# A change to a kernel

A Trainium2 kernel in raw Bass. Each change is traced through the code before it is run; then its result is given, and at the end why.

## The inputs

From the reference program:

~~~python
kernel_name = 'mk_early_fusion_d1_tok_img768_r4_66c0dc'
~~~

The reference program's inputs, by name, type and shape:

~~~text
x: float32 [16, 3, 128, 128]
txt: float32 [16, 32, 192]
L0_tok_conv_w: float32 [192, 3, 16, 16]
L0_tok_conv_b: float32 [192]
L0_tok_wq: float32 [192, 192]
L0_tok_bq: float32 [192]
L0_tok_wk: float32 [192, 192]
L0_tok_bk: float32 [192]
L0_tok_wv: float32 [192, 192]
L0_tok_bv: float32 [192]
L0_tok_wo: float32 [192, 192]
L0_tok_bo: float32 [192]
L0_attn_W_in: float32 [192, 768]
L0_attn_conv_w: float32 [4, 1, 384]
L0_attn_conv_b: float32 [384]
L0_attn_W_x: float32 [384, 80]
L0_attn_W_dt: float32 [48, 384]
L0_attn_b_dt: float32 [384]
L0_attn_A_log: float32 [384, 16]
L0_attn_D_param: float32 [384]
L0_attn_W_out: float32 [384, 192]
L0_ffn_w_in: float32 [1024, 192]
L0_ffn_g_in: float32 [192]
L0_ffn_w_out: float32 [192, 512]
L0_ffn_g_out: float32 [512]
~~~

## The kernel

This version passes the check below. Parts that the changes do not touch are left out, as marked.

~~~python
from contextlib import ExitStack
import math
import concourse.bass as bass
from concourse import mybir
F32 = mybir.dt.float32
BF16 = mybir.dt.bfloat16
ALU = mybir.AluOpType
ACT = mybir.ActivationFunctionType
AX = mybir.AxisListType
NB, NP, NT = 16, 64, 32
L = NP + NT
D = 192
F = 96
# ... lines 14 to 16 left out
PAIRS = NB // 2
GP = 512
DI, CT = 384, 3
NS = 16
RANK = 48
HB = NB // 2
HT = HB * L
FH = 512
KW = 4
MAGIC = 12582912.0
SMALL_T = 2.0 ** -8
# ... lines 28 to 38 stand in the diff
           ("x", 2), ("dt", 2), ("x", 3), ("dt", 3))
B_COUNT = {"turn": 2, "in": 6, "x": 2, "dt": 3}
B_FIRST = {w: sum(B_COUNT[v[0]] for v in B_ORDER[:i]) for i, w in enumerate(B_ORDER)}
B_ALL = 4 * sum(B_COUNT.values())
# ... lines 43 to 52 stand in the diff
        sems = {}
        def sem(name):
            if name not in sems:
                sems[name] = ctx.enter_context(nc.semaphore(name))
            return sems[name]
        CST = sb("cst_sb", [128, 262])
        ident, half_ident, headmask = CST[:, 0:128], CST[:, 128:256], CST[0:F, 256:262]
        v128 = sb("v128", [128, 69])
        convw = v128[:, 0:12].rearrange("p (m k) -> p m k", k=KW)
        convb, bdt, dpar = v128[:, 12:15], v128[:, 15:18], v128[:, 18:21]
# ... lines 63 to 68 stand in the diff
        diagD = sb("diagD", [128, CT, 128])
        v96 = sb("v96", [F, 8])
        w_in_sb = sb("w_in_sb", [F, 2, 2 * DI])
        w_xd_sb = sb("w_xd_sb", [128, CT, RANK])
        w_xbc_sb = sb("w_xbc_sb", [128, CT, 2 * NS])
        w_dt_sb = sb("w_dt_sb", [RANK, DI])
        w_out_sb = sb("w_out_sb", [128, CT, D])
        f_in_q = sb("f_in_q", [F, 2, 2 * FH], BF16)
        f_out_q = sb("f_out_q", [128, 4, D], BF16)
        g_in_bc = sb("g_in_bc", [F, D])
        g_out_bc = sb("g_out_bc", [F, FH])
        bo_bc = sb("bo_bc", [NP, D])
        ones = sb("ones", [128, 128])
        wsum = sb("wsum", [128, 2])
# ... lines 83 to 89 stand in the diff
        def carve(n, lanes=128, at=None):
            if at is not None:
                used[0] = at
            a = used[0]
            used[0] += n
            assert used[0] <= BIG, used[0]
            return big[0:lanes, a:a + n]
# ... lines 97 to 103 stand in the diff
        later = [group(GROUP0 + 2 * GROUP), group(2 * GROUP)]
        du = [group(GROUP0 + 3 * GROUP), group(3 * GROUP)]
        sres = [group(GATES), group(GATES + GROUP)]
        qT = carve(2048, F, at=0).rearrange("p (h m t) -> p h m t", h=2, m=2)
        kT = carve(2048, F).rearrange("p (h m t) -> p h m t", h=2, m=2)
        kbd = carve(2 * 2 * HPT * 128, F).rearrange("p (s m j t) -> p s m j t", s=2, m=2, j=HPT)
        prob = carve(2 * 768).rearrange("p (s c) -> p s c", s=2)
        pT = carve(2 * 768).rearrange("p (s g q) -> p s g q", s=2, g=6)
        vbd = carve(NB * 6 * 34).rearrange("p (b g c) -> p b g c", b=NB, g=6)
        ao = carve(2 * D).rearrange("p (s c) -> p s c", s=2)
        aoT = carve(256, F).rearrange("p (m t) -> p m t", m=2)
        smax = carve(2 * HEADS).rearrange("p (s c) -> p s c", s=2)
        rden = carve(2 * HEADS).rearrange("p (s c) -> p s c", s=2)
        wA = carve(4 * 2 * D, F).rearrange("p (w m n) -> p w m n", w=4, m=2)
        wq_sb, wk_sb, wv_sb, wo_sb = (wA[:, i] for i in range(4))
        f_in_raw = carve(2048, F)
        f_out_raw = carve(768)
        tT = carve(2048, F, at=GATES).rearrange("p (h m t) -> p h m t", h=2, m=2)
        f_tmp = carve(2048)
        xs = [carve(KT * GP, at=GROUP0 + i * KT * GP).rearrange("p (k t) -> p k t", k=KT) for i in range(2)]
        cw_sb = carve(KT * D).rearrange("p (k n) -> p k n", k=KT)
        def b_scratch(at):
            xn = carve(QB * D, L, at=at).rearrange("p (b c) -> p b c", b=QB)
            xnT = carve(2 * QT, F).rearrange("p (m t) -> p m t", m=2)
            xd = carve(QT, RANK)
            return xn, xnT, xd
        B_SIZE = QB * D + 3 * QT
        B_AT = [b_scratch(GATES - B_SIZE * (q + 1)) for q in range(4)]
        PRE_AT = GATES - 4 * B_SIZE
        pres = [carve(CT * QT, at=PRE_AT - CT * QT * (q + 1)).rearrange("p (m t) -> p m t", m=CT) for q in range(2)]
        late = sb("late", [128, 2, (CT + 1) * QT])
        pres += [late[:, i, 0:CT * QT].rearrange("p (m t) -> p m t", m=CT) for i in range(2)]
        B_AT[2:] = [(*B_AT[a][0:2], late[0:RANK, i, CT * QT:(CT + 1) * QT]) for i, a in enumerate((2, 0))]
        def part(groups, q, m=slice(0, CT)):
            return groups[q // 2][:, m, QT * (q % 2):QT * (q % 2) + QT]
        bcs = sb("bcs", [2 * NS, QT])
        bst = sb("bst", [L, QB, 6])
# ... lines 141 to 149 stand in the diff
        st = carve(4 * 20 * QB, L).rearrange("p (s k b) -> p s k b", s=4, k=20)
        dst = carve(4 * QB * 6, L).rearrange("p (s b c) -> p s b c", s=4, b=QB)
        dmv = carve(4 * QB * 2, L).rearrange("p (s b c) -> p s b c", s=4, b=QB)
        qTb = carve(4 * QB * D // 2, F).bitcast(BF16).rearrange("p (s b m t) -> p s b m t", s=4, b=QB, m=2)
        sq = carve(2 * FH // 2, L, at=RINGS).bitcast(BF16).rearrange("p (s c) -> p s c", s=2)
        y2T = carve(2 * 4 * L // 2).bitcast(BF16).rearrange("p (s g t) -> p s g t", s=2, g=4)
        yq = carve(2 * FH, L).rearrange("p (s c) -> p s c", s=2)
# ... lines 157 to 173 stand in the diff
            return bank((4, 6)[b % 2])
        FFN_OUT_BANK = bank(7)
        LOADS = {"x1": 1, "cw": 1, "v": 3, "qkv": 3, "wo": 2, "txt": 1, "ffn": 2, "mix": 5, "g": 2}
        block = ctx.enter_context(nc.Block())
        @block.sync
        def _(sp):
            def load(name, dst, src):
                sp.dma_start(dst, src).then_inc(sem("ld_" + name), 16)
# ... lines 182 to 191 left out
            load("wo", bo_bc[:, :], bo.partition_broadcast(NP))
# ... lines 193 to 197 left out
            load("mix", w_xbc_sb[:, :, :], w_xbc)
            load("mix", w_dt_sb[:, :], w_dt)
# ... lines 200 to 218 stand in the diff
                             h[:, QB * q:QB * (q + 1), :]).then_inc(sem("out_stored"), 16)
# ... lines 220 to 229 stand in the diff
                ins.then_inc(sem("pool_chain"), 1)
                pool.wait_ge(sem("pool_chain"), chain[0])
            link(nc.gpsimd.memset(minus_half[:, :], -0.5))
            link(nc.gpsimd.memset(vbd, 0.0))
            link(nc.gpsimd.memset(vbd[0:64, :, :, HD:HD + 1], 1.0))
# ... lines 235 to 237 left out
            for p in range(PAIRS):
# ... lines 239 to 242 left out
                nc.gpsimd.tensor_tensor(
                    kbd[:, p % 2],
                    kT[:, hf, :, c:c + 128].unsqueeze(2).broadcast_to([F, 2, HPT, 128]),
                    headmask.unsqueeze(1).unsqueeze(3).broadcast_to([F, 2, HPT, 128]),
                    ALU.mult).then_inc(sem("kbd_ready"), 1)
# ... lines 248 to 252 left out
            def series(q):
                t = part(later, q)
                pool.wait_ge(sem("tt_ready"), q + 1)
                link(nc.gpsimd.tensor_scalar(part(du, q), t, -0.5, 1.0, ALU.mult, ALU.add))
                nc.gpsimd.tensor_tensor(part(du, q), part(du, q), t, ALU.mult).then_inc(sem("series_ready"), 1)
            def times_u(q):
# ... lines 259 to 291 stand in the diff
            def rstd_in(q):
                v = st[:, q, 2]
                pool.wait_ge(sem("var_ready"), q + 1)
                nc.gpsimd.tensor_tensor(v, v, minus_half[0:L, :], ALU.pow).then_inc(sem("rstd_ready"), 1)
            def gain_in(q):
                pool.wait_ge(sem("ld_g"), 16 * LOADS["g"])
                pool.wait_ge(sem("xn_scaled"), q + 1)
                X = xq[:, q % 2]
                nc.gpsimd.tensor_tensor(X, X, g_in_bc[:, :].unsqueeze(1).broadcast_to([L, QB, D]), ALU.mult
                                        ).then_inc(sem("xg_ready"), 1)
            def gain_out(b):
                pool.wait_ge(sem("sq_done"), b + 1)
                y = yf[:, (b // QB) % 2, b % QB, :]
                nc.gpsimd.tensor_tensor(y, y, g_out_bc[:, :], ALU.mult).then_inc(sem("yg_ready"), 1)
# ... lines 306 to 309 left out
            for q in range(4):
                rsqrt_norm()
# ... lines 312 to 335 stand in the diff
                gain_out(QB * q + 1)
                if q == 0:
# ... lines 338 to 346 left out
        def _(pe):
# ... lines 348 to 350 left out
            for hf in range(2):
                if hf:
                    pe.wait_ge(sem("ld_x1"), 16)
                for m in range(2):
                    for k in range(KT):
                        if hf == 0 and m == 0 and k % 2 == 0:
                            pe.wait_ge(sem("ld_x0_%d" % k), 16)
                        ins = mm(bank(2 * hf + m)[0:F, :], cw_sb[:, k, F * m:F * (m + 1)], xs[hf][:, k, :],
# ... lines 359 to 361 left out
            mm(bank(7)[:, 0:2], ones[:, :], wsum[:, :], True, True).then_inc(sem("wsum_ps"), 1)
            pe.wait_ge(sem("ld_qkv"), 16 * LOADS["qkv"])
            at = 4
            for hf in range(2):
                pe.wait_ge(sem("qkv_sb"), 2 * hf + 2)
                for w in (wq_sb, wk_sb):
                    for m in range(2):
                        if at == 7:
                            pe.wait_ge(sem("wmean_ready"), 1)
                        if at >= 8:
                            pe.wait_ge(sem("qkv_sb"), at - 7)
# ... lines 373 to 455 left out
            def in_proj(q):
# ... lines 457 to 459 left out
                pe.wait_ge(sem("b_left"), B_FIRST["turn", q] + 2)
                for j in range(2 * CT):
                    k = B_FIRST["in", q] + j
# ... lines 463 to 465 left out
                    for m in range(2):
                        ins = mm(b_bank(k)[:, 0:QT], w_in_sb[:, m, 128 * j:128 * j + 128], xnT[:, m, :],
                                 m == 0, m == 1)
                    ins.then_inc(sem("b_ps"), 1)
            def x_proj(q):
                pe.wait_ge(sem("u_ready"), q + 1)
                for k, w, n in ((B_FIRST["x", q], w_xd_sb, RANK), (B_FIRST["x", q] + 1, w_xbc_sb, 2 * NS)):
                    bank_free(k)
                    for m in range(CT):
                        ins = mm(b_bank(k)[0:n, 0:QT], w[:, m, :], part(u, q, m), m == 0, m == CT - 1)
                    ins.then_inc(sem("b_ps"), 1)
            def dt_proj(q):
                pe.wait_ge(sem("b_left"), B_FIRST["x", q] + 1)
                for m in range(CT):
                    k = B_FIRST["dt", q] + m
# ... lines 481 to 503 stand in the diff
                    pe.wait_ge(sem(held[front_of(j)][0]), held[front_of(j)][1])
# ... lines 505 to 511 stand in the diff
                        t = L * ((2 * j + b2) % HB)
                        for m in range(CT):
                            ins = mm(o_[0:L, D * b2:D * b2 + D], sres[q // 2][:, m, t:t + L], w_out_sb[:, m, :],
# ... lines 515 to 524 left out
                    ins.then_inc(sem("q1T_ps"), 1)
            def ffn_in(b):
# ... lines 527 to 533 stand in the diff
                for n in range(2):
                    for m in range(2):
                        ins = mm(bank(g + n)[0:L, :], qTb[:, q, b % QB, m, :],
# ... lines 537 to 575 left out
                    turn_xn(0)
                    in_proj(0)
# ... lines 578 to 603 stand in the diff
            ffn_in(2)
            ffn_in(3)
# ... lines 606 to 609 left out
            for q in range(1, 4):
                for b in range(QB * q + 2, min(QB * q + 6, NB)):
# ... lines 612 to 617 left out
        def _(act):
            chain = [0]
            def link(ins):
                chain[0] += 1
                ins.then_inc(sem("act_chain"), 1)
                act.wait_ge(sem("act_chain"), chain[0])
            act.dma_start(cw_sb, cw).then_inc(sem("ld_cw"), 16)
            act.wait_ge(sem("ld_v"), 16 * LOADS["v"])
            av = Aneg[:, :, :].rearrange("p n m -> p (n m)")
            act.wait_ge(sem("alog_ready"), 1)
            nc.scalar.activation(av, av, ACT.Exp).then_inc(sem("expA"), 1)
            at = 0
            def evac(dst, bias):
                nonlocal at
                act.wait_ge(sem("qkv_ps"), at + 1)
                nc.scalar.activation(dst, bank(at % 8)[0:F, :], ACT.Identity, bias=bias).then_inc(sem("qkv_sb"), 1)
# ... lines 634 to 643 left out
            for hf in range(2):
                for s in range(2):
                    act.wait_ge(sem("qkv_ps"), at + 1)
# ... lines 647 to 653 left out
                    at += 1
            def turned(q):
                for m in range(2):
                    k = B_FIRST["turn", q] + m
                    act.wait_ge(sem("b_ps"), k + 1)
                    nc.scalar.activation(B_AT[q][1][:, m, :], b_bank(k)[0:F, 0:QT], ACT.Copy).then_inc(sem("b_left"), 1)
            def in_proj(q):
                for j in range(CT):
                    k = B_FIRST["in", q] + j
                    act.wait_ge(sem("b_ps"), k + 1)
                    nc.scalar.activation(part(du, q, j), b_bank(k)[:, 0:QT], ACT.Copy)
                    nc.scalar.activation(part(u, q, j), b_bank(k)[:, 0:QT], ACT.Identity, bias=convb[:, j:j + 1],
                                         scale=convw[:, j, KW - 1:KW]).then_inc(sem("b_left"), 1)
                for j in range(CT):
                    k = B_FIRST["in", q] + CT + j
                    act.wait_ge(sem("b_ps"), k + 1)
                    nc.scalar.activation(part(sres, q, j), b_bank(k)[:, 0:QT], ACT.Silu).then_inc(sem("b_left"), 1)
            def silu_u(q):
                act.wait_ge(sem("conv_done"), q + 1)
                nc.scalar.activation(part(u, q), part(u, q), ACT.Silu).then_inc(sem("u_ready"), 1)
            def x_proj(q):
                xd = B_AT[q][2]
                act.wait_ge(sem("b_ps"), B_FIRST["x", q] + 1)
                nc.scalar.activation(xd, b_bank(B_FIRST["x", q])[0:RANK, 0:QT], ACT.Copy).then_inc(sem("b_left"), 1)
                act.wait_ge(sem("b_ps"), B_FIRST["x", q] + 2)
                if q:
                    act.wait_ge(sem("bc_stored"), 32 * q)
# ... lines 681 to 687 stand in the diff
                    k = B_FIRST["dt", q] + m
                    act.wait_ge(sem("b_ps"), k + 1)
                    nc.scalar.activation(pres[q][:, m, :], b_bank(k)[:, 0:QT], ACT.Identity, bias=bdt[:, m:m + 1])
                    nc.scalar.activation(part(later, q, m), b_bank(k)[:, 0:QT], ACT.Abs, bias=bdt[:, m:m + 1]
                                         ).then_inc(sem("b_left"), 1)
                act.wait_ge(sem("b_left"), B_FIRST["dt", q] + 3)
            def logs(q):
# ... lines 695 to 713 stand in the diff
                    act.wait_ge(sem("sq_done"), b - 1)
                nc.scalar.activation(sq[:, b % 2], yf[:, (b // QB) % 2, b % QB, :], ACT.Square,
                                     accum_out=st[:, b // QB, 9, b % QB:b % QB + 1]).then_inc(sem("sq_done"), 1)
            def scale_in(q):
                act.wait_ge(sem("shift_ready"), q + 1)
                for b in range(QB):
                    ins = nc.scalar.activation(xq[:, q % 2, b, :], h[:, QB * q + b, :], ACT.Identity,
                                               bias=st[:, q, 1, b:b + 1], scale=st[:, q, 2, b:b + 1])
                ins.then_inc(sem("xn_scaled"), 1)
            def quant_in(q):
                act.wait_ge(sem("q1_scale"), q + 1)
                for b in range(QB):
                    X = xq[:, q % 2, b, :]
                    ins = nc.scalar.activation(X, X, ACT.Identity, bias=magic[0:L, 0:1], scale=st[:, q, 6, b:b + 1])
                    if b % 2:
                        ins.then_inc(sem("q1_ready"), 1)
            def q1_out(q):
                for j in (2 * q, 2 * q + 1):
                    act.wait_ge(sem("q1T_ps"), j + 1)
                    nc.scalar.activation(
                        qTb[:, q, 2 * (j % 2):2 * (j % 2) + 2].rearrange("p b m t -> p (b m t)"),
                        front_bank(j)[0:F, 0:4 * L], ACT.Identity, bias=magic[0:F, 1:2]).then_inc(sem("q1T_sb"), 1)
            def silu_gate(b):
# ... lines 737 to 739 left out
                nc.scalar.activation(sg[:, b % 2, :], bank(gate_banks(b) + 1)[0:L, :], ACT.Silu,
                                     scale=st[:, b // QB, 8, b % QB:b % QB + 1]).then_inc(sem("sg_ready"), 1)
            def q2_out(b):
# ... lines 743 to 745 left out
                nc.scalar.activation(y2T[:, b % 2].rearrange("p g t -> p (g t)"), q2T_bank(b)[:, 0:4 * L], ACT.Identity,
                                     bias=magic[:, 1:2]).then_inc(sem("q2T_sb"), 1)
# ... lines 748 to 750 left out
            for i in range(PAIRS + 4):
# ... lines 752 to 757 left out
                if 0 <= p < PAIRS:
# ... lines 759 to 761 left out
                    nc.scalar.activation(pT[:, p % 2].rearrange("p g q -> p (g q)"), bank(2, 2)[:, 0:768], ACT.Copy
                                         ).then_inc(sem("pT_sb"), 1)
                p = i - 3
                if 0 <= p < PAIRS:
# ... lines 766 to 768 left out
                    for m in range(2):
                        ins = nc.scalar.activation(aoT[:, m, :], bank(5)[0:F, 128 * m:128 * m + 128], ACT.Identity,
                                                   bias=v96[:, 6 + m:7 + m])
# ... lines 772 to 778 left out
            for q in range(3):
# ... lines 780 to 787 left out
                    dt_proj(q)
                    logs(q)
# ... lines 790 to 816 stand in the diff
                if q == 0:
                    silu_gate(0)
# ... lines 819 to 839 left out
                    quant_in(2)
                    q1_out(2)
# ... lines 842 to 852 stand in the diff
                ins.then_inc(sem("dve_chain"), 1)
                dve.wait_ge(sem("dve_chain"), chain[0])
# ... lines 855 to 860 left out
            V.memset(ones[:, :], 1.0)
            V.memset(guard[:, :], HALF_LN_GUARD)
            V.memset(magic[:, 0:1], MAGIC)
            V.memset(magic[:, 1:2], -MAGIC)
            link(V.memset(keep[:, :], 1.0))
            link(V.memset(keep[:, :].rearrange("p (b l) -> p b l", b=QB)[:, :, L - 1:L], 0.0))
# ... lines 867 to 873 stand in the diff
            V.tensor_reduce(wsum[0:F, 0:1], f_in_raw, AX.X, ALU.add, apply_absolute_value=True)
            V.tensor_reduce(wsum[:, 1:2], f_out_raw, AX.X, ALU.add, apply_absolute_value=True
                            ).then_inc(sem("wsum_ready"), 1)
# ... lines 877 to 882 stand in the diff
                            ).then_inc(sem("wmean_ready"), 1)
            dve.wait_ge(sem("wmean_ready"), 1)
            link(V.reciprocal(wscale[:, :], wmean[:, :]))
            for raw, n, lanes, i, quantized in ((f_in_raw, 2048, F, 0, f_in_q[:, :, :]), (f_out_raw, 768, 128, 1, f_out_q[:, :, :])):
                tmp = f_tmp[0:lanes, 0:n]
                link(V.tensor_scalar(tmp, raw, wscale[0:lanes, i:i + 1], MAGIC, ALU.mult, ALU.add))
                link(V.tensor_scalar(tmp, tmp, MAGIC, -1.0, ALU.subtract, ALU.max))
                link(V.tensor_scalar(quantized.rearrange("p m n -> p (m n)"), tmp, 1.0, None, ALU.min))
            dve.wait_ge(sem("ld_wo"), 16 * LOADS["wo"])
            def softmax_in(p):
                sc = bank(0, 2)[:, :].rearrange("p (m c) -> p m c", m=2)[:, :, 0:HPT * NP].rearrange(
# ... lines 894 to 896 left out
                link(V.tensor_reduce(mx, sc, AX.X, ALU.max))
                if p >= 2:
                    dve.wait_ge(sem("pT_ps"), p - 1)
                V.tensor_tensor(prob[:, p % 2].rearrange("p (m j t) -> p m j t", m=2, j=HPT), sc,
                                mx.unsqueeze(3).broadcast_to([128, 2, HPT, NP]), ALU.subtract
                                ).then_inc(sem("s_read"), 1)
            def softmax_out(p):
                ov = bank(4)[:, 0:HEADS * 17].rearrange("p (h c) -> p h c", c=17)
                dve.wait_ge(sem("o_ps"), p + 1)
                link(V.reciprocal(rden[:, p % 2, :], ov[:, :, HD]))
# ... lines 907 to 911 left out
            def add_bo(p):
                dve.wait_ge(sem("wo_ps"), p + 1)
                V.tensor_tensor(h[0:NP, 2 * p:2 * p + 2, :], bank(6)[0:NP, 0:2 * D].rearrange("p (b c) -> p b c", b=2),
                                bo_bc[:, :].unsqueeze(1).broadcast_to([NP, 2, D]), ALU.add).then_inc(sem("h_sb"), 1)
            def norm(q):
# ... lines 917 to 928 left out
                for b in range(QB):
                    ins = V.tensor_scalar(xn[:, b, :], h[:, QB * q + b, :], rstd[:, b:b + 1], nmr[:, b:b + 1],
                                          ALU.mult, ALU.add)
                ins.then_inc(sem("xn_ready"), 1)
            def conv(q):
                for j in range(CT):
                    dve.wait_ge(sem("b_left"), B_FIRST["in", q] + 1 + j)
                    xi = part(du, q, j).rearrange("p (b l) -> p b l", b=QB)
                    xv = part(u, q, j).rearrange("p (b l) -> p b l", b=QB)
                    for s in range(1, KW):
                        ins = V.scalar_tensor_tensor(xv[:, :, s:L], xi[:, :, 0:L - s], convw[:, j, KW - 1 - s:KW - s],
                                                     xv[:, :, s:L], ALU.mult, ALU.add)
                        if s < KW - 1:
                            link(ins)
                ins.then_inc(sem("conv_done"), 1)
            def softplus(q):
                dl = part(delta, q)
                dve.wait_ge(sem("lg_ready"), q + 1)
                for m in range(CT):
                    ins = V.scalar_tensor_tensor(part(delta, q, m), part(later, q, m), SMALL_T, part(delta, q, m),
                                                 ALU.is_ge, ALU.mult)
                link(ins)
                dve.wait_ge(sem("series_ready"), q + 1)
                link(V.tensor_tensor(dl, part(du, q), dl, ALU.max))
                for m in range(CT):
                    V.scalar_tensor_tensor(part(delta, q, m), pres[q][:, m, :], 0.0, part(delta, q, m), ALU.max, ALU.add
                                           ).then_inc(sem("delta_ready"), 1)
                for m in range(CT):
# ... lines 957 to 996 stand in the diff
                for j in range(2):
                    b = QB * q + 2 * j
                    dve.wait_ge(sem("op_ps"), 2 * q + j + 1)
                    V.tensor_tensor(h[:, b:b + 2, :], front_bank(2 * q + j)[0:L, 0:2 * D].rearrange(
                        "p (b c) -> p b c", b=2), h[:, b:b + 2, :], ALU.add).then_inc(sem("h_mid"), 1)
# ... lines 1002 to 1004 left out
                link(ins)
                for b in range(QB):
                    ins = V.bn_aggr(dmv[:, q, b, :], dst[:, q, b, :])
                link(ins)
                V.tensor_scalar(S[:, 2], dmv[:, q, :, 1], 1.0 + RMS_EPS, RMS_EPS * LN_EPS, ALU.mult, ALU.add
                                ).then_inc(sem("var_ready"), 1)
            def shift_in(q):
                S = st[:, q]
                dve.wait_ge(sem("rstd_ready"), q + 1)
                V.scalar_tensor_tensor(S[:, 1], dmv[:, q, :, 0], -1.0, S[:, 2], ALU.mult, ALU.mult
                                       ).then_inc(sem("shift_ready"), 1)
            def max_in(q):
                S = st[:, q]
                dve.wait_ge(sem("xg_ready"), q + 1)
                link(V.tensor_reduce(S[:, 3], xq[:, q % 2], AX.X, ALU.max, apply_absolute_value=True))
                link(V.tensor_scalar(S[:, 4], S[:, 3], Q_EPS, None, ALU.max))
                link(V.reciprocal(S[:, 5], S[:, 4]))
                V.tensor_scalar(S[:, 8], S[:, 4], wmean[0:L, 0:1], 1.0 / 127.0, ALU.mult, ALU.mult)
                V.tensor_scalar(S[:, 6], S[:, 5], 127.0, None, ALU.mult).then_inc(sem("q1_scale"), 1)
# ... lines 1024 to 1027 left out
            def mean_square(q):
# ... lines 1029 to 1032 left out
                V.tensor_scalar(S[:, 11], S[:, 11], 1.0 / FH, RMS_EPS, ALU.mult, ALU.add).then_inc(sem("msq_ready"), 1)
# ... lines 1034 to 1049 left out
            def quant_out(b):
# ... lines 1051 to 1054 left out
                V.tensor_scalar(yq[:, b % 2, :], yf[:, q % 2, b % QB, :], st[:, q, 15, b % QB:b % QB + 1], MAGIC,
                                ALU.mult, ALU.add).then_inc(sem("q2_ready"), 1)
            def finish(b):
                dve.wait_ge(sem("f2_ps"), b + 1)
                V.scalar_tensor_tensor(h[:, b, :], FFN_OUT_BANK[0:L, 0:D], st[:, b // QB, 16, b % QB:b % QB + 1],
                                       h[:, b, :], ALU.mult, ALU.add).then_inc(sem("h_final"), 1)
# ... lines 1061 to 1073 left out
            conv(1)
            conv(2)
            softplus(0)
# ... lines 1077 to 1104 stand in the diff
                times_up(b + 1)
                if q == 0:
# ... lines 1107 to 1199 left out
~~~

## The check

Each version is built for the chip and then run in the instruction-level simulator with its race detector on. The run must end, and the outputs must be finite and agree with the reference within bounds. A version can fail by a data race, a semaphore race, a deadlock, NaN or inf, wrong values, a read of memory that it has not written, or a refusal by the build. The simulator fills memory that was never written with NaN and refuses most reads of bytes that still belong to an earlier tile.

## Change 1, to the kernel above

~~~diff
--- before.py
+++ after.py
@@ -28,11 +28,14 @@
 LN_EPS, RMS_EPS, Q_EPS = 1e-5, 1e-6, 1e-5
 HALF_LN_GUARD = 0.5 * 12.0 * math.log(10.0)
 A_LOG_TOP = 80.0
-UNITS = 2 * CT
-TURNS = NS // 2
-POOL_C = (False, True, True, False, False, False)
 QB = 4
 QT = QB * L
+NQ = NB // QB
+STEPS = NQ * NS
+RING = 4
+PAIR = 2
+A_LOG_LOW = -80.0
+EDGE_DECAY = 256.0
 B_ORDER = (("turn", 0), ("in", 0), ("turn", 1), ("in", 1),
            ("turn", 2), ("x", 0), ("in", 2), ("dt", 0),
            ("turn", 3), ("x", 1), ("dt", 1), ("in", 3),
@@ -43,10 +46,11 @@
 SCORES0_AT = 2
 NORM_STEPS, IN0_STEP, CONV0_STEP = (7, 9), 8, 11
 GROUP = CT * HT
-BIG = 10 * GROUP + 3 * UNITS * HT
+STEP = CT * QT
+BIG = 10 * GROUP + 3 * RING * STEP
 def early_fusion(nc, x_cols, txt, cw, vec96, wq, wk, wv, wo, bo, vec128, w_in, w_xd, w_xbc, w_dt, w_out,
                  f_in, f_out, g_in, g_out, cst, out):
-    bc_dram = nc.dram_tensor("bc_rows", (2, NS, 2, HT), F32).ap()
+    bc_dram = nc.dram_tensor("bc_rows", (NQ, NS, 2, QT), F32).ap()
     with ExitStack() as ctx:
         def sb(name, shape, dt=F32):
             return ctx.enter_context(nc.sbuf_tensor(name, shape, dt))
@@ -63,6 +67,7 @@
         alog = v128[:, 21:69]
         Aneg = sb("Aneg", [128, NS, CT])
         Ahalf = sb("Ahalf", [128, NS, CT])
+        edge = sb("edge", [128, CT])
         guard = sb("guard", [128, 1])
         magic = sb("magic", [128, 2])
         minus_half = sb("minus_half", [128, QB])
@@ -83,7 +88,7 @@
         wmean = sb("wmean", [128, 2])
         wscale = sb("wscale", [128, 2])
         h = sb("h", [L, NB, D])
-        bc = sb("bc", [128, 2, 2, HT])
+        bc = sb("bc", [128, RING, 2, QT])
         keep = sb("keep", [128, QT])
         big = sb("big", [128, BIG])
         used = [0]
@@ -97,7 +102,7 @@
         def group(at):
             return carve(GROUP, at=at).rearrange("p (m t) -> p m t", m=CT)
         RINGS = 4 * GROUP
-        GATES = RINGS + 3 * UNITS * HT
+        GATES = RINGS + 3 * RING * STEP
         GROUP0 = GATES + 2 * GROUP
         u = [group(GROUP0), group(0)]
         delta = [group(GROUP0 + GROUP), group(GROUP)]
@@ -141,9 +146,8 @@
         bmv = sb("bmv", [L, QB, 2])
         rstd = sb("rstd", [L, QB])
         nmr = sb("nmr", [L, QB])
-        aR = carve(UNITS * HT, at=RINGS).rearrange("p (s b l) -> p s b l", s=UNITS, b=HB)
-        gR = carve(UNITS * HT).rearrange("p (s b l) -> p s b l", s=UNITS, b=HB)
-        vR = carve(UNITS * HT).rearrange("p (s t) -> p s t", s=UNITS)
+        gR = carve(RING * STEP, at=RINGS + RING * STEP).rearrange("p (s m t) -> p s m t", s=RING, m=CT)
+        vR = carve(RING * STEP).rearrange("p (s m t) -> p s m t", s=RING, m=CT)
         xq = carve(2 * QB * D, L, at=GROUP0).rearrange("p (s b c) -> p s b c", s=2, b=QB)
         sg = carve(2 * FH, L).rearrange("p (s c) -> p s c", s=2)
         yf = carve(2 * QB * FH, L).rearrange("p (s b c) -> p s b c", s=2, b=QB)
@@ -157,17 +161,22 @@
         PS = ctx.enter_context(nc.psum_tensor("PS", [128, 8 * 512], F32))
         def bank(i, n=1):
             return PS[:, 512 * i:512 * (i + n)]
-        Y_PIECES = (((0, 512), (512, 768)), ((768, 1024), (1024, 1536)), ((1536, 2048), (2048, 2304)))
+        def y_of(m):
+            return bank(m)[:, 0:QT]
+        y_all = bank(0, CT).rearrange("p (m t) -> p m t", m=CT)[:, :, 0:QT]
+        def state_of(m):
+            return bank(CT + m)[:, 0:QT]
+        pair_states = bank(CT, PAIR).rearrange("p (m t) -> p m t", m=PAIR)[:, :, 0:QT]
         def b_bank(k):
             return bank(b_bank_of(k))
         def b_bank_of(k):
             if k < B_FIRST["turn", 1]:
                 return (7, 0, 1)[k % 3]
-            return k % 8 if k < B_FIRST["x", 2] else 5 + k % 3
+            return k % 8 if k < B_FIRST["x", 2] else 6 + k % 2
         def gate_banks(b):
             return 2 * (b % 2)
         def front_of(j):
-            return 5 + j % 2 if j < HB // 2 else 5
+            return 6 + j % 2 if j < HB - 2 else 5
         def front_bank(j):
             return bank(front_of(j))
         def q2T_bank(b):
@@ -200,19 +209,14 @@
             load("mix", w_out_sb[:, :, :], w_out)
             load("g", g_in_bc[:, :], g_in.partition_broadcast(F))
             load("g", g_out_bc[:, :], g_out.partition_broadcast(F))
-            for hf in range(2):
-                sp.wait_ge(sem("bc_stored"), 64 * (hf + 1))
-                with sp.Fori(0, TURNS) as i:
-                    free = i + hf * TURNS + 1
-                    for s in range(2):
-                        sp.wait_ge(sem("v_ready%d" % (CT * s + CT - 1)), free)
-                        sp.dma_start(bc[:, s, 0, :], bc_dram[hf, i * 2 + s, 0].partition_broadcast(128)
-                                     ).then_inc(sem("b_here%d" % s), 16)
-                    for s in range(2):
-                        for r in range(CT * s, CT * s + CT):
-                            sp.wait_ge(sem("c_done%d" % r), free)
-                        sp.dma_start(bc[:, s, 1, :], bc_dram[hf, i * 2 + s, 1].partition_broadcast(128)
-                                     ).then_inc(sem("c_here%d" % s), 16)
+            for g in range(STEPS):
+                if g % NS == 0:
+                    sp.wait_ge(sem("bc_stored"), 32 * (g // NS + 1))
+                if g >= RING:
+                    sp.wait_ge(sem("pair_c_done"), g - RING + 1)
+                    sp.wait_ge(sem("last_c_done"), g - RING + 1)
+                sp.dma_start(bc[:, g % RING], bc_dram[g // NS, g % NS].partition_broadcast(128)
+                             ).then_inc(sem("bc_here%d" % (g % RING)), 16)
             for q in range(NB // QB):
                 sp.wait_ge(sem("h_final"), QB * (q + 1))
                 sp.dma_start(out[QB * q:QB * (q + 1)].rearrange("b l d -> l b d"),
@@ -220,10 +224,6 @@
             sp.wait_ge(sem("out_stored"), 16 * (NB // QB))
         @block.gpsimd
         def _(pool):
-            for r in range(UNITS):
-                pool.sem_inc(sem("v_ready%d" % r), 1)
-                if POOL_C[r]:
-                    pool.sem_inc(sem("c_done%d" % r), 1)
             chain = [0]
             def link(ins):
                 chain[0] += 1
@@ -259,33 +259,31 @@
                 pool.wait_ge(sem("delta_ready"), CT * (q + 1))
                 nc.gpsimd.tensor_tensor(part(du, q), part(delta, q), part(u, q), ALU.mult).then_inc(sem("du_ready"), 1)
                 pool.wait_ge(sem("du_ready"), q + 1)
-            def turns(hf, first, last):
-                with pool.Fori(first, last) as i:
-                    free = i + hf * TURNS + 1
-                    here = free + 1
-                    def du_b(r):
-                        s, m = r // CT, r % CT
-                        if m == 0:
-                            pool.wait_ge(sem("b_here%d" % s), free * 16)
-                        pool.wait_ge(sem("y_acc%d" % r), free)
-                        nc.gpsimd.tensor_tensor(vR[:, r, :], du[hf][:, m, :], bc[:, s, 0, :],
-                                                ALU.mult).then_inc(sem("v_ready%d" % r), 1)
-                    def times_c(r):
-                        s = r // CT
-                        pool.wait_ge(sem("c_here%d" % s), free * 16)
-                        pool.wait_ge(sem("hg_done%d" % r), here)
-                        nc.gpsimd.tensor_tensor(vR[:, r, :], vR[:, r, :], bc[:, s, 1, :],
-                                                ALU.mult).then_inc(sem("c_done%d" % r), 1)
-                    lead = 4
-                    for r in range(UNITS + lead):
-                        if r < UNITS:
-                            du_b(r)
-                        if r >= lead and POOL_C[r - lead]:
-                            times_c(r - lead)
-                pool.wait_ge(sem("v_ready%d" % (UNITS - 1)), hf * TURNS + last + 1)
-                for r in range(UNITS):
-                    if POOL_C[r]:
-                        pool.wait_ge(sem("c_done%d" % r), hf * TURNS + last + 1)
+            def edges(q):
+                pool.wait_ge(sem("later_ready"), CT * (q + 1))
+                pool.wait_ge(sem("edge_ready"), 1)
+                d = part(delta, q).rearrange("p m (b l) -> p m b l", b=QB)[:, :, :, 0]
+                nc.gpsimd.tensor_tensor(d, ones[:, 0:CT * QB].rearrange("p (m b) -> p m b", m=CT),
+                                        edge[:, :].unsqueeze(2).broadcast_to([128, CT, QB]), ALU.mult
+                                        ).then_inc(sem("edges_in"), 1)
+            def times_b(g):
+                q, r = g // NS, g % RING
+                pool.wait_ge(sem("bc_here%d" % r), 16 * (g // RING + 1))
+                if g >= RING:
+                    pool.wait_ge(sem("y_acc"), g - RING + 1)
+                nc.gpsimd.tensor_tensor(vR[:, r], part(du, q), bc[:, r, 0:1, :].broadcast_to([128, CT, QT]),
+                                        ALU.mult).then_inc(sem("v_ready"), 1)
+            def times_c(g):
+                r = g % RING
+                pool.wait_ge(sem("pair_done"), g + 1)
+                nc.gpsimd.tensor_tensor(vR[:, r, 0:PAIR], vR[:, r, 0:PAIR],
+                                        bc[:, r, 1:2, :].broadcast_to([128, PAIR, QT]), ALU.mult
+                                        ).then_inc(sem("pair_c_done"), 1)
+            def steps(first, last):
+                for g in range(first, last):
+                    if g + 2 < STEPS:
+                        times_b(g + 2)
+                    times_c(g)
             def rsqrt_norm():
                 rsqrt(rstd[:, :])
                 pool.wait_ge(sem("rs_out"), turns_rs[0])
@@ -312,24 +310,32 @@
             for q in range(2):
                 series(q)
                 times_u(q)
+            edges(0)
+            edges(1)
             pool.wait_ge(sem("edges_set"), 1)
             pool.wait_ge(sem("b_left"), B_FIRST["x", 2])
-            turns(0, 0, 4)
+            times_b(0)
+            times_b(1)
+            steps(0, 16)
             series(2)
-            turns(0, 4, 5)
+            steps(16, 20)
             times_u(2)
-            turns(0, 5, 7)
+            steps(20, 22)
+            edges(2)
+            steps(22, 28)
             series(3)
-            turns(0, 7, TURNS)
+            steps(28, 32)
             times_u(3)
-            turns(1, 0, 3)
+            steps(32, 34)
+            edges(3)
+            steps(34, 44)
             rstd_in(0)
-            turns(1, 3, 4)
+            steps(44, 48)
             gain_in(0)
             rstd_in(1)
-            turns(1, 4, 5)
+            steps(48, 52)
             gain_in(1)
-            turns(1, 5, TURNS)
+            steps(52, STEPS)
             rstd_in(2)
             for q in range(4):
                 gain_out(QB * q)
@@ -481,23 +487,24 @@
                     bank_free(k)
                     mm(b_bank(k)[:, 0:QT], w_dt_sb[:, 128 * m:128 * m + 128], B_AT[q][2], True, True
                        ).then_inc(sem("b_ps"), 1)
-            def start_y(hf):
-                if hf:
-                    pe.wait_ge(sem("yg_done"), CT)
+            def start_y(q):
+                if q:
+                    pe.wait_ge(sem("yg_done"), q)
                 for m in range(CT):
-                    for c0, c1 in Y_PIECES[m]:
-                        pe.matmul(PS[:, c0:c1], diagD[:, m, :], u[hf][:, m, c0 - HT * m:c1 - HT * m],
-                                  start=(c0 != HT), stop=False, skip_group_check=True)
-            def turns(hf, first, last):
-                with pe.Fori(first, last) as i:
-                    here = i + hf * TURNS + 2
-                    for r in range(UNITS):
-                        m = r % CT
-                        pe.wait_ge(sem("c_done%d" % r), here)
-                        for c0, c1 in Y_PIECES[m]:
-                            ins = pe.matmul(PS[:, c0:c1], half_ident, vR[:, r, c0 - HT * m:c1 - HT * m],
-                                            start=False, stop=True, skip_group_check=True)
-                        ins.then_inc(sem("y_acc%d" % r), 1)
+                    pe.matmul(y_of(m), diagD[:, m, :], part(u, q, m), start=True, stop=False, skip_group_check=True)
+            def steps(first, last):
+                for g in range(first, last):
+                    r = g % RING
+                    if g % NS == 0:
+                        start_y(g // NS)
+                    for m in range(CT):
+                        if m == 0:
+                            pe.wait_ge(sem("pair_c_done"), g + 1)
+                        if m == PAIR:
+                            pe.wait_ge(sem("last_c_done"), g + 1)
+                        ins = pe.matmul(y_of(m), half_ident, vR[:, r, m], start=False, stop=True,
+                                        skip_group_check=True)
+                    ins.then_inc(sem("y_acc"), 1)
             held = {}
             def front(j, reader):
                 if front_of(j) in held:
@@ -505,7 +512,7 @@
                 held[front_of(j)] = (reader, j + 1)
                 return front_bank(j)
             def out_proj(q):
-                pe.wait_ge(sem("yg_done"), CT * (q // 2) + CT)
+                pe.wait_ge(sem("yg_done"), q + 1)
                 for j in (2 * q, 2 * q + 1):
                     o_ = front(j, "h_mid")
                     for b2 in range(2):
@@ -527,7 +534,7 @@
                 q = b // QB
                 pe.wait_ge(sem("q1T_sb"), b // 2 + 1)
                 if b == 0:
-                    pe.wait_ge(sem("yg_done"), 2 * CT)
+                    pe.wait_ge(sem("yg_done"), NQ)
                 if b >= 2:
                     pe.wait_ge(sem("yf_ready"), b - 1)
                 g = gate_banks(b)
@@ -578,26 +585,22 @@
             for what, q in B_ORDER[2:B_ORDER.index(("dt", 2))]:
                 {"turn": turn_xn, "in": in_proj, "x": x_proj, "dt": dt_proj}[what](q)
             pe.wait_ge(sem("b_left"), B_FIRST["x", 2])
-            for r in range(UNITS):
-                pe.sem_inc(sem("y_acc%d" % r), 1)
-            start_y(0)
+            steps(0, 11)
             dt_proj(2)
-            turns(0, 0, 3)
+            steps(11, 19)
             x_proj(3)
-            turns(0, 3, 5)
+            steps(19, 23)
             dt_proj(3)
-            turns(0, 5, TURNS)
-            start_y(1)
+            steps(23, 36)
             pe.wait_ge(sem("b_left"), B_ALL)
-            turns(1, 0, 1)
             out_proj(0)
-            turns(1, 1, 2)
+            steps(36, 40)
             out_proj(1)
-            turns(1, 2, 6)
+            steps(40, 54)
             turn_q1(0)
-            turns(1, 6, 7)
+            steps(54, 60)
             turn_q1(1)
-            turns(1, 7, TURNS)
+            steps(60, STEPS)
             ffn_in(0)
             ffn_in(1)
             out_proj(2)
@@ -681,7 +684,7 @@
                 nc.scalar.activation(bcs[:, :], b_bank(B_FIRST["x", q] + 1)[0:2 * NS, 0:QT], ACT.Copy).then_inc(sem("b_left"), 1)
                 act.wait_ge(sem("b_left"), B_FIRST["x", q] + 2)
                 for s in range(2):
-                    act.dma_start(bc_dram[q // 2, :, s, QT * (q % 2):QT * (q % 2) + QT],
+                    act.dma_start(bc_dram[q, :, s, :],
                                   bcs[NS * s:NS * (s + 1), :]).then_inc(sem("bc_stored"), 16)
             def dt_proj(q):
                 for m in range(CT):
@@ -695,19 +698,31 @@
                 nc.scalar.activation(part(later, q), part(later, q), ACT.Exp, scale=-1.0).then_inc(sem("tt_ready"), 1)
                 act.wait_ge(sem("tt_ready"), q + 1)
                 nc.scalar.activation(part(delta, q), part(later, q), ACT.Ln, bias=1.0).then_inc(sem("lg_ready"), 1)
-            def turns(hf, first, last):
-                with act.Fori(first, last) as i:
-                    free = i + hf * TURNS + 1
-                    for r in range(UNITS):
-                        s, m = r // CT, r % CT
-                        dl = delta[hf][:, m, :].rearrange("p (b l) -> p b l", b=HB)
-                        lt = later[hf][:, m, :].rearrange("p (b l) -> p b l", b=HB)
-                        act.wait_ge(sem("scan_done%d" % r), free)
-                        nc.scalar.activation(aR[:, r, :, 1:L], dl[:, :, 1:L], ACT.Exp,
-                                             scale=Aneg[:, i * 2 + s, m:m + 1]).then_inc(sem("a_ready%d" % r), 1)
-                        act.wait_ge(sem("hg_done%d" % r), free)
-                        nc.scalar.activation(gR[:, r, :, 0:L - 1], lt[:, :, 1:L], ACT.Tanh, bias=guard[:, :],
-                                             scale=Ahalf[:, i * 2 + s, m:m + 1]).then_inc(sem("g_ready%d" % r), 1)
+            def steps(first, last):
+                for g in range(first, last):
+                    q, n, r = g // NS, g % NS, g % RING
+                    if n == 0:
+                        act.wait_ge(sem("edges_in"), q + 1)
+                        act.wait_ge(sem("later_ready"), CT * (q + 1))
+                    def decay(m):
+                        nc.scalar.activation(state_of(m), part(delta, q, m), ACT.Exp, scale=Aneg[:, n, m:m + 1]
+                                             ).then_inc(sem("a_ready%d" % m), 1)
+                    def guards(m):
+                        lt = part(later, q, m).rearrange("p (b l) -> p b l", b=QB)
+                        return nc.scalar.activation(
+                            gR[:, r, m].rearrange("p (b l) -> p b l", b=QB)[:, :, 0:L - 1], lt[:, :, 1:L], ACT.Tanh,
+                            bias=guard[:, :], scale=Ahalf[:, n, m:m + 1])
+                    if g:
+                        act.wait_ge(sem("pair_done"), g)
+                    for m in range(PAIR):
+                        decay(m)
+                    for m in range(PAIR):
+                        ins = guards(m)
+                    ins.then_inc(sem("g_pair"), 1)
+                    guards(PAIR).then_inc(sem("g_last"), 1)
+                    if g:
+                        act.wait_ge(sem("last_c_done"), g)
+                    decay(PAIR)
             def square(b):
                 act.wait_ge(sem("yf_ready"), b + 1)
                 if b >= 2:
@@ -790,27 +805,25 @@
                 if q == 1:
                     in_proj(3)
             act.wait_ge(sem("edges_set"), 1)
-            turns(0, 0, 3)
+            steps(0, 12)
             silu_u(3)
             dt_proj(2)
             logs(2)
-            turns(0, 3, 5)
+            steps(12, 20)
             x_proj(3)
-            turns(0, 5, 6)
+            steps(20, 24)
             dt_proj(3)
             logs(3)
-            turns(0, 6, TURNS)
-            act.wait_ge(sem("later_ready"), 4 * CT)
-            turns(1, 0, 4)
+            steps(24, 48)
             scale_in(0)
-            turns(1, 4, 5)
+            steps(48, 52)
             scale_in(1)
-            turns(1, 5, 6)
+            steps(52, 56)
             quant_in(0)
-            turns(1, 6, 7)
+            steps(56, 60)
             q1_out(0)
             quant_in(1)
-            turns(1, 7, TURNS)
+            steps(60, STEPS)
             q1_out(1)
             for q in range(4):
                 b = QB * q
@@ -842,11 +855,6 @@
             outs(3)
         @block.vector
         def _(dve):
-            for r in range(UNITS):
-                dve.sem_inc(sem("scan_done%d" % r), 1)
-                dve.sem_inc(sem("hg_done%d" % r), 1)
-                if not POOL_C[r]:
-                    dve.sem_inc(sem("c_done%d" % r), 1)
             chain = [0]
             def link(ins):
                 chain[0] += 1
@@ -867,7 +875,7 @@
             link(V.memset(wsum[:, :], 0.0))
             dve.wait_ge(sem("ld_v"), 16 * LOADS["v"])
             av = Aneg[:, :, :].rearrange("p n m -> p (n m)")
-            V.tensor_scalar(av, alog, A_LOG_TOP, None, ALU.min).then_inc(sem("alog_ready"), 1)
+            V.tensor_scalar(av, alog, A_LOG_TOP, A_LOG_LOW, ALU.min, ALU.max).then_inc(sem("alog_ready"), 1)
             for m in range(CT):
                 V.tensor_scalar(diagD[:, m, :], ident, dpar[:, m:m + 1], None, ALU.mult)
             dve.wait_ge(sem("ld_ffn"), 16 * LOADS["ffn"])
@@ -877,6 +885,9 @@
             dve.wait_ge(sem("expA"), 1)
             link(V.tensor_scalar(av, av, -1.0, None, ALU.mult))
             V.tensor_scalar(Ahalf[:, :, :].rearrange("p n m -> p (n m)"), av, 0.5, None, ALU.mult)
+            link(V.tensor_reduce(edge[:, :], Aneg[:, :, :].rearrange("p n m -> p m n"), AX.X, ALU.max))
+            link(V.reciprocal(edge[:, :], edge[:, :]))
+            V.tensor_scalar(edge[:, :], edge[:, :], -EDGE_DECAY, None, ALU.mult).then_inc(sem("edge_ready"), 1)
             dve.wait_ge(sem("wsum_ps"), 1)
             V.tensor_scalar(wmean[:, 0:1], bank(7)[:, 0:1], 1.0 / (2 * FH * D), Q_EPS, ALU.mult, ALU.max)
             V.tensor_scalar(wmean[:, 1:2], bank(7)[:, 1:2], 1.0 / (FH * D), Q_EPS, ALU.mult, ALU.max
@@ -957,40 +968,44 @@
                     dve.wait_ge(sem("delta_ready"), CT * q + m + 1)
                     V.tensor_tensor_scan(part(later, q, m)[:, ::-1], keep[:, ::-1], part(delta, q, m)[:, ::-1],
                                          0.0, ALU.mult, ALU.add).then_inc(sem("later_ready"), 1)
-            def turns(hf, first, last):
-                with dve.Fori(first, last) as i:
-                    free = i + hf * TURNS + 1
-                    here = free + 1
-                    def scan(r):
-                        v = vR[:, r, :]
-                        dve.wait_ge(sem("a_ready%d" % r), free)
-                        dve.wait_ge(sem("v_ready%d" % r), here)
-                        V.tensor_tensor_scan(v, aR[:, r].rearrange("p b l -> p (b l)"), v, 0.0, ALU.mult, ALU.add
-                                             ).then_inc(sem("scan_done%d" % r), 1)
-                    def guarded(r):
-                        v = vR[:, r, :]
-                        dve.wait_ge(sem("g_ready%d" % r), free)
-                        dve.wait_ge(sem("scan_done%d" % r), here)
-                        V.scalar_tensor_tensor(v, gR[:, r].rearrange("p b l -> p (b l)"), 1.0, v, ALU.add, ALU.mult
-                                               ).then_inc(sem("hg_done%d" % r), 1)
-                    def times_c(r):
-                        s, v = r // CT, vR[:, r, :]
-                        dve.wait_ge(sem("c_here%d" % s), free * 16)
-                        dve.wait_ge(sem("hg_done%d" % r), here)
-                        V.tensor_tensor(v, v, bc[:, s, 1, :], ALU.mult).then_inc(sem("c_done%d" % r), 1)
-                    for r in range(UNITS + 2):
-                        if r < UNITS:
-                            scan(r)
-                        if 0 <= r - 1 < UNITS:
-                            guarded(r - 1)
-                        if 0 <= r - 2 < UNITS and not POOL_C[r - 2]:
-                            times_c(r - 2)
-            def gate(hf):
-                for m in range(CT):
-                    dve.wait_ge(sem("y_acc%d" % (CT + m)), TURNS * (hf + 1) + 1)
-                for m in range(CT):
-                    V.tensor_tensor(sres[hf][:, m, :], PS[:, HT * m:HT * (m + 1)], sres[hf][:, m, :], ALU.mult
-                                    ).then_inc(sem("yg_done"), 1)
+            def scan(g, m):
+                h_ = state_of(m)
+                dve.wait_ge(sem("a_ready%d" % m), g + 1)
+                dve.wait_ge(sem("v_ready"), g + 1)
+                V.tensor_tensor_scan(h_, h_, vR[:, g % RING, m, :], 0.0, ALU.mult, ALU.add
+                                     ).then_inc(sem("scan_done%d" % m), 1)
+            def guard_pair(g):
+                r = g % RING
+                dve.wait_ge(sem("g_pair"), g + 1)
+                for m in range(PAIR):
+                    dve.wait_ge(sem("scan_done%d" % m), g + 1)
+                V.scalar_tensor_tensor(vR[:, r, 0:PAIR], gR[:, r, 0:PAIR], 1.0, pair_states, ALU.add, ALU.mult
+                                       ).then_inc(sem("pair_done"), 1)
+            def guard_last(g):
+                h_ = state_of(PAIR)
+                dve.wait_ge(sem("g_last"), g + 1)
+                dve.wait_ge(sem("scan_done%d" % PAIR), g + 1)
+                V.scalar_tensor_tensor(h_, gR[:, g % RING, PAIR], 1.0, h_, ALU.add, ALU.mult
+                                       ).then_inc(sem("last_done"), 1)
+            def times_c(g):
+                r = g % RING
+                dve.wait_ge(sem("bc_here%d" % r), 16 * (g // RING + 1))
+                dve.wait_ge(sem("last_done"), g + 1)
+                V.tensor_tensor(vR[:, r, PAIR], state_of(PAIR), bc[:, r, 1, :], ALU.mult
+                                ).then_inc(sem("last_c_done"), 1)
+            def steps(first, last):
+                for g in range(first, last):
+                    scan(g, 0)
+                    if g:
+                        guard_last(g - 1)
+                    scan(g, 1)
+                    if g:
+                        times_c(g - 1)
+                    guard_pair(g)
+                    scan(g, PAIR)
+            def gate(q):
+                dve.wait_ge(sem("y_acc"), NS * (q + 1))
+                V.tensor_tensor(part(sres, q), y_all, part(sres, q), ALU.mult).then_inc(sem("yg_done"), 1)
             dve.wait_ge(sem("ld_g"), 16 * LOADS["g"])
             def stats_in(q):
                 S = st[:, q]
@@ -1077,28 +1092,33 @@
             softplus(1)
             dve.wait_ge(sem("b_left"), B_FIRST["in", 3])
             dve.wait_ge(sem("later_ready"), 2 * CT)
-            link(V.memset(aR[:, :, :, 0:1], 0.0))
-            V.memset(gR[:, :, :, L - 1:L], 1.0).then_inc(sem("edges_set"), 1)
+            V.memset(gR.rearrange("p s m (b l) -> p (s m b) l", l=L)[:, :, L - 1:L], 1.0).then_inc(sem("edges_set"), 1)
             conv(3)
-            turns(0, 0, 4)
+            steps(0, 16)
             softplus(2)
-            turns(0, 4, 7)
+            steps(16, 18)
+            gate(0)
+            steps(18, 28)
             softplus(3)
-            turns(0, 7, TURNS)
-            gate(0)
-            turns(1, 0, 2)
+            steps(28, 34)
+            gate(1)
+            steps(34, 40)
             stats_in(0)
-            turns(1, 2, 3)
+            steps(40, 44)
             shift_in(0)
             stats_in(1)
-            turns(1, 3, 4)
+            steps(44, 48)
             shift_in(1)
-            turns(1, 4, 5)
+            steps(48, 50)
+            gate(2)
+            steps(50, 52)
             max_in(0)
-            turns(1, 5, 6)
+            steps(52, 56)
             max_in(1)
-            turns(1, 6, TURNS)
-            gate(1)
+            steps(56, STEPS)
+            guard_last(STEPS - 1)
+            times_c(STEPS - 1)
+            gate(3)
             for q in range(4):
                 b = QB * q
                 times_up(b)
~~~

### Trace

**Step 1, hunks in order.**
- Constants: UNITS, TURNS and POOL_C go. NQ=4, STEPS=64, RING=4, PAIR=2, A_LOG_LOW and EDGE_DECAY come.
- BIG and `bc_dram` reshaped to (4,16,2,384); new tile `edge`; `bc` becomes four slots.
- GATES; `aR` removed; `gR`, `vR` reshaped.
- PSUM: y in banks 0-2, states in 3-5, late b-banks 6/7, `front_of` 6/7 for j<6, else 5.
- SP: 64 unrolled loads on `bc_here0..3`.
- Pool: `edges`, `times_b`, `times_c`, new schedule.
- PE: `start_y(q)`, `steps`, the `yg_done` counts.
- ACT: store target, `steps`, `A_LOG_LOW` consumers.
- DVE: edge arithmetic, `scan`, `guard_pair`, `guard_last`, `times_c`, `gate(q)`, schedule.
- Pre-increments of semaphores are removed with the waits that used them.

**Step 2, space.** GROUP=2304, STEP=1152, RING*STEP=4608, equal to the old 6*768, so BIG is unchanged. `bc` stays at 4*2*384=3072 words. Only `edge` adds 12 bytes. The total is not formed here.

**Step 3, aliasing.** gR is GATES-9216..-4608, vR GATES-4608..GATES. B_SIZE=1920. pres[0] is -8832..-7680 and pres[1] -9984..-8832, both under gR. Can the memset hit live pres? DVE waits `later_ready` 2*CT, after softplus(0) and softplus(1) read them. B_AT[2] (-5760..-3840) lies partly under gR; `b_left` >= B_FIRST["in",3] covers in_proj(2). vR lies over B_AT[0], which q=3 also uses; Pool waits `b_left` >= 42, the end of in_proj(3). xd and pres for q=2,3 are in `late`. `sq`, `y2T`, `yq` take 1920 words from RINGS, below gR. No overlap of live data.

**Step 4, batch edges.** aR[...,0]=0 is gone; what resets the state at each l=0? `edge` = -256/max(A), positive, so exp(A*edge) <= exp(-256), zero in fp32. With A_log at -80, edge is about 1.4e37, finite. At both extremes together the product may overflow, and on the chip ScalarE gives exp(-inf)=0. Is the original delta still needed? `times_u(q)` precedes `edges(q)` on Pool and waits `du_ready`; the DVE scan of delta is covered by `later_ready` CT*(q+1). guards read `lt[:, :, 1:L]` only. ACT waits `edges_in` q+1. `ones` and `edge` are written before `edge_ready`, and VectorE is FIFO. The reset holds.

**Step 5, operands.** scan: PSUM state and SBUF vR in, PSUM out. guard_pair: gR [128,2,384] with `pair_states` [128,2,384], SBUF out. guard_last, times_c and gate each have one PSUM tensor input. The Trainium skill's PSUM page allows one PSUM input on VectorE and 4-byte writes; all are fp32. Pool touches SBUF only. Each y matmul is 384 columns in one bank, and each bank gets one start=True per q, so no start clears another group's bits.

**Step 6, ring by hand.** g=0: ACT decay(0), decay(1), guards, decay(2). DVE scan(0,0), scan(0,1), guard_pair(0), scan(0,2). g=1: ACT waits pair_done 1 before rewriting banks 3 and 4, and last_c_done 1 before bank 5. Does ACT's bank-5 wait block DVE? DVE reaches times_c(0) after scan(1,0), guard_last(0), scan(1,1), which need only a_ready0/1 and g_last 1, all issued earlier. No cycle. ACT on 3/4 while DVE is on 5 is a different bank.

g=4 reuses slot 0: `times_b(4)` waits y_acc 1, which follows pair_c_done 1 and last_c_done 1, so PE, Pool and DVE are finished. SP waits both c_done >= 1 before refilling bc slot 0; Pool's reading of half 0 came before v_ready, hence before pair_done. gR slot 0 is free through pair_done 4 and the last_c_done 3 seen a step earlier. g=63: `g+2<STEPS` stops times_b; DVE's tail runs guard_last(63) and times_c(63), so counts reach 64.

**Step 7, DMA counts.** Each x_proj stores twice, adding 32; SP waits 32*(q+1), and ACT waits 32*q before the next pair. On bc_here0, load g=4 is issued only after both readers of g=0 passed their waits of 16, so no foreign increment meets them. The store target [16,384] matches `bcs`; the load is [2,384] broadcast.

**Step 8, late projections.** Does any engine wait in a ring?
- PE steps(0,11) needs last_c_done 11, from DVE step 11, fed by ACT step 11. dt_proj(2) then meets ACT after 12.
- DVE softplus(2) follows step 15 and needs Pool series(2), which needs pair_done 16 and tt_ready 3; both arrive. ACT step 16 waits only for DVE to resume.
- PE x_proj(3) after step 18; ACT after 19. dt_proj(3) after 22; ACT after 23.
- Pool series(3) after 27 meets DVE softplus(3) after 27; times_b(29) needs y_acc 26.
- times_u(2) precedes times_b(32), issued at g=30; edges(2) precedes ACT g=32; edges(3) precedes g=48.

**Step 9, gates.** gate(0) sits after DVE step 17 and needs y_acc 16, whose last_c_done 16 comes in step 16. PE start_y(1) waits yg_done 1. DVE step 17 needs times_b(17), which needs y_acc 14: available. Likewise gate(1) after 33 (v_ready 34 needs y_acc 31, reached by PE step 30) and gate(2) after 49 (times_b(49) needs y_acc 46). These resolve.

**Step 10, norm interleave.** rstd_in(0) after Pool 43 pairs with stats_in(0) after DVE 39 and shift_in(0) after 43. gain_in(0) waits ACT scale_in(0) after 47. turn_q1(0) holds PE at y_acc 54 until quant_in(0) after ACT 55; step 55 needs times_b(55), y_acc 52. turn_q1(1) holds y_acc 60 until ACT 59, which needs 56. No cycle. xq, yf and st lie over q=0,1 groups; their last readers are at g=31, far earlier through pair_done and v_ready.

**Step 11, banks 6/7.** k=42..51 alternate 6,7, after k=38,39 in the same banks. `bank_free` is left out; its rule cannot be read. out_proj(0) comes after `b_left` B_ALL. Out_proj(2), j=4,5, waits q1T_sb 3 and 4 through `held`. Bank 5 for j=6 has no held entry, but PE has waited last_c_done 64 and yg_done 4. `q2T_bank` odd is 6 and FFN_OUT_BANK is 7, so turn_q1(2) in 6/7 must finish before those. Its place on PE is left out; ACT's `q1_out(2)` is printed inside the tail loop, but its order against the q2 outputs is not shown. This stays open, without a demonstrated collision. ffn_in(0) waits yg_done NQ before bank 0, and bank 3 is free after PE's step 63.

**Step 12, weighing.** No certain fault appears. The riskiest new access is ACT's `decay` into the PSUM state banks that VectorE has just read; `act.wait_ge(sem("pair_done"), g)` and `act.wait_ge(sem("last_c_done"), g)` close it. The residual risk is a PSUM race on banks 6/7 in unseen tail lines. The forecast is a pass.

Verdict before the run: it passes the check (chance of passing: 80 in 100).

### Result

The version passed the check. It also gave the right result on a Trainium2 chip.

## Why change 1 passed

A near version deadlocked:

~~~text
DeadlockException: Deadlock detected!
simulate(): machine quiescent with 55 timeline(s) still parked — deadlock:
  core 0 I-1338: parked on SemWait { wait: SyncWait { sync_type: semaphore, id: 135, ant_name: Some("b_left"), wait_mode: sem_ge_imm, wait_value: Some(45), wait_reg: None }, receive_overhead_ns: 29 }
  core 0 I-2366: parked on SemWait { wait: SyncWait { sync_type: semaphore, id: 117, ant_name: Some("last_c_done"), wait_mode: sem_ge_imm, wait_value: Some(6), wait_reg: None }, receive_overhead_ns: 8 }
[cut]
~~~

From that version to this one:

~~~diff
--- before.py
+++ after.py
@@ -586,11 +586,11 @@
                 {"turn": turn_xn, "in": in_proj, "x": x_proj, "dt": dt_proj}[what](q)
             pe.wait_ge(sem("b_left"), B_FIRST["x", 2])
-            steps(0, 2)
+            steps(0, 11)
             dt_proj(2)
-            steps(2, 12)
+            steps(11, 19)
             x_proj(3)
-            steps(12, 20)
+            steps(19, 23)
             dt_proj(3)
-            steps(20, 36)
+            steps(23, 36)
             pe.wait_ge(sem("b_left"), B_ALL)
             out_proj(0)
~~~

The easiest place to break was the pause for `dt_proj(2)` on PE. ACT reaches its own `dt_proj(2)` only after `steps(0, 12)`. Its step 11 waits for `last_c_done` 11, which DVE gives in step 11 after `scan(11, 0)` and `scan(11, 1)`. Those need `v_ready` 12, so Pool's `times_b(11)` must pass `y_acc` 8. PE's `steps(0, 11)` supplies 11 before the pause.

The near version ran only `steps(0, 2)`. With `y_acc` at 2, `times_b(5)` passes, while `times_b(6)` waits for 3. DVE then stops at `scan(6, 0)`, before `times_c(5)`. ACT at g=6 asks for `last_c_done` 6 and sees 5, which matches the second printed line. PE is likely the `b_left` 45 line: k=46 shares its bank with k=44, which ACT has not evacuated (`bank_free` is left out, and the message names no engines). PE waits for ACT, ACT for DVE, DVE for Pool, and Pool for PE.

The deciding rule is the code's: `pool.wait_ge(sem("y_acc"), g - RING + 1)` lets the vR ring run at most four steps ahead of PE's sums. The later pauses hold too: `x_proj(3)` has 19 against 8 needed, `dt_proj(3)` 23 against 20.

The trace in hindsight. The forecast was right. Step 8 decided it, lining up the pauses of PE and ACT, but it omitted the count that matters: ACT step 11 needs `y_acc` 8 and PE has 11. Step 6 is false: "which need only a_ready0/1 and g_last 1". `scan` also waits for `v_ready` (2 here), the very link that failed in the near version, and `guard_last` and `times_c` wait for `scan_done2`, `bc_here0` and `last_done`. Step 9 is false: "v_ready 34 needs y_acc 31"; `times_b(33)` needs 33-4+1 = 30. Step 3 overstates with "both under gR": `pres[1]` starts 768 words below `gR`, where nothing live lies. Step 1 lists "`A_LOG_LOW` consumers" under ACT, but its only use is DVE's `V.tensor_scalar(av, alog, A_LOG_TOP, A_LOG_LOW, ...)`. Step 11 rested on left-out lines (`bank_free`, the tail); the pass settles its doubt about banks 6/7 for the simulator, and the chip gave the right result.

To carry over. When unrolled ring steps are interleaved with projections on several queues, count for each pause how many slots the paused consumer has already freed, and compare that with the last step the awaited engine must finish before it serves the pause.
